# A change to a kernel

A Trainium2 kernel in raw Bass. Each change is traced through the code before it is run; then its result is given, and at the end why.

## The inputs

The reference program's inputs, by name, type and shape:

~~~text
L0_attn_x: float32 [8, 256, 128]
L0_attn_in_w: float32 [256, 128]
L0_attn_in_b: float32 [256]
L0_attn_conv_w: float32 [256, 1, 4]
L0_attn_conv_b: float32 [256]
L0_attn_xp_w: float32 [32, 256]
L0_attn_xp_b: float32 [32]
L0_attn_out_w: float32 [128, 16]
L0_attn_out_b: float32 [128]
L0_ffn_w1_w: float32 [512, 128]
L0_ffn_w1_s: float32 [512]
L0_ffn_w2_w: float32 [512, 128]
L0_ffn_w2_s: float32 [512]
L0_ffn_h1_w: float32 [512, 512]
L0_ffn_h1_s: float32 [512]
L0_ffn_h2_w: float32 [512, 512]
L0_ffn_h2_s: float32 [512]
L0_ffn_w3_w: float32 [128, 512]
L0_ffn_w3_s: float32 [128]
L1_attn_wq: float32 [128, 1024]
L1_attn_wk: float32 [128, 1024]
L1_attn_wv: float32 [128, 1024]
L1_attn_wo: float32 [1024, 128]
L1_attn_W1: float32 [16, 64, 64]
L1_attn_b1: float32 [16, 1, 64]
L1_attn_theta: float32 [16, 64, 1]
L1_attn_theta_bias: float32 [16, 1, 1]
L1_attn_alpha: float32 [64]
L1_attn_gamma: float32 [16, 1, 64]
L1_attn_beta: float32 [16, 1, 64]
L1_ffn_gate_w: float32 [8, 128]
L1_ffn_gate_b: float32 [8]
L1_ffn_w1: float32 [8, 128, 512]
L1_ffn_b1: float32 [8, 512]
L1_ffn_w2: float32 [8, 512, 128]
L1_ffn_b2: float32 [8, 128]
L1_ffn_sw1: float32 [128, 512]
L1_ffn_sb1: float32 [512]
L1_ffn_sw2: float32 [512, 128]
L1_ffn_sb2: float32 [128]
~~~

## The kernel

This version passes the check below. Parts that the changes do not touch are left out, as marked.

~~~python
from contextlib import ExitStack
import concourse.bass as bass
from concourse import mybir
F32 = mybir.dt.float32
F32R = mybir.dt.float32r
U32 = mybir.dt.uint32
ALU = mybir.AluOpType
ACT = mybir.ActivationFunctionType
AX_X = mybir.AxisListType.X
P = 128
BATCH, SEQ, D = 8, 256, 128
TOK = BATCH * SEQ
NB = 512
NBLK = TOK // NB
BPB = NB // SEQ
HID = 512
KC = HID // P
DI, NST, TAPS = 256, 16, 4
DC = DI // P
PAD = TAPS - 1
NH, HD, CH = 16, 64, 64
NCH = SEQ // CH
NQ = NH // 2
QD = NQ * HD
EXP = 8
NE = EXP + 1
NT = TOK // P
QUADS = 10
HALF = 32
SLOTS = QUADS * 4 * P
# ... lines 31 to 40 left out
M_CENTER, M_MEAN, M_NEG, M_IDENT = range(4)
class Signal:
    def __init__(self, sem, per):
        self.sem, self.per = sem, per
    def at(self, i, k):
        return i * self.per + (k + self.per)
    def before(self, i, k):
        return i * self.per + k
def build(nc, a, out):
    with ExitStack() as ctx:
        def sb(name, shape, dt=F32):
            return ctx.enter_context(nc.sbuf_tensor(name, shape, dt))
        def sem(name):
            return ctx.enter_context(nc.semaphore(name))
# ... lines 55 to 60 left out
        xn = sb("xn", [P, TOK])
        mats = sb("mats", [P, 4 * P])
        cols = sb("cols", [P, NCOLS])
        def mat(n):
            return mats[:, n * P:(n + 1) * P]
# ... lines 66 to 72 left out
        wq = sb("wq", [P, 2, NH * HD], F32R)
        wk = sb("wk", [P, 2, NH * HD], F32R)
        wt = sb("wt", [P, 2, NH * HD], F32R)
        sw1 = sb("sw1", [P, 2, HID], F32R)
        xb_s = sb("xb_s", [P, 2, NB], F32R)
        shift = sb("shift", [HALF + 1, NH * HD], F32R)
        both = sb("both", [HALF + 1, P], F32R)
        wo = sb("wo", [P, NQ, D])
        sw2 = sb("sw2", [P, KC, D])
        wtile = sb("wtile", [P, 3, 2, HID])
# ... lines 83 to 89 stand in the diff
        tile_e = sb("tile_e", [P, QUADS * 4], U32)
        mb2 = sb("mb2", [EXP, D])
        gw = sb("gw", [P, NH + EXP])
        w_th, gate_w = gw[:, 0:NH], gw[:, NH:NH + EXP]
        wqo = sb("wqo", [P, D])
# ... lines 95 to 101 stand in the diff
            used[0] += n
            assert used[0] <= 12288
            return work[:, used[0] - n:used[0]]
        hpad = cut(DC * BPB * (PAD + SEQ)).rearrange("p (c b s) -> p c b s", c=DC, b=BPB)
        conv = cut(DC * NB).rearrange("p (c n) -> p c n", c=DC)
        hs = cut(DC * NB).rearrange("p (c n) -> p c n", c=DC)
        u0 = cut(KC * NB).rearrange("p (c n) -> p c n", c=KC)
        g1 = cut(KC * NB).rearrange("p (c n) -> p c n", c=KC)
        g2 = u0
        ssm = cut(5 * NB).rearrange("p (c n) -> p c n", c=5)
        res = cut(NB)
# ... lines 113 to 116 left out
        xqT = cut(NQ * NB).rearrange("p (q n) -> p q n", q=NQ)
        hid = cut(KC * NB).rearrange("p (f n) -> p f n", f=KC)
        hidt = cut(2 * KC * P).rearrange("p (b f t) -> p b f t", b=2, f=KC)
        combT = l0[0:EXP, 5 * NH * HD:5 * NH * HD + NB]
        xh, gx, eg, esum, ktok = (l0[:, n * NH * HD:(n + 1) * NH * HD] for n in range(5))
# ... lines 122 to 150 left out
        rows, steps, ends, tiles, bases = (acc[:, 1536 + n:1536 + n + w] for n, w in (
# ... lines 152 to 154 left out
        share = small[:, 256:256 + 2 * NT]
        zeros = ybuf[:, 1, 0]
        ps = ctx.enter_context(nc.psum_tensor("ps", [P, 8 * NB], F32))
        def bank(n, rows=P, a0=0):
            return ps[a0:a0 + rows, n * NB:(n + 1) * NB]
# ... lines 160 to 163 left out
        ys_dram = nc.dram_tensor("ys_dram", (SLOTS, D), F32, kind="Internal").ap()
# ... lines 165 to 194 left out
            sem(n) for n in ("b_gate", "b_gz", "b_th", "b_idx", "b_comb", "b_ct", "b_ctc"))
        b_eta, c_st = sem("b_eta"), sem("c_st")
        b_xs = signal("b_xs", 2)
        x_st = sem("x_st")
        x_ld = sem("x_ld")
# ... lines 200 to 208 stand in the diff
        z_ve = signal("z_ve", 2 * NCH)
        z_r = signal("z_r", 2 * NCH)
        z_xh = signal("z_xh", 2 * NCH)
        z_eg = signal("z_eg", 2 * NCH)
        z_es = signal("z_es", 2 * NCH)
        q_pe = signal("q_pe", 2 * NCH)
        q_sq = signal("q_sq", 2 * NCH)
        q_ve = signal("q_ve", 2 * NCH)
        q_r = signal("q_r", 2 * NCH)
        q_n = signal("q_n", 2 * NCH)
        t_out = signal("t_out", 1)
        t_res = signal("t_res", 1)
        t_dma = sem("t_dma")
        b_step = sem("b_step")
        RING0 = 4
        ring = []
        def ring_pair(kind, i, c, who):
            ring.extend(((kind, i, (c, p)), who) for p in range(2))
        def ring_each(kind, i, who):
# ... lines 228 to 277 stand in the diff
        ring_no = {k: n for n, (k, _) in enumerate(ring)}
# ... lines 279 to 287 stand in the diff
            return t[:, :].rearrange("p (q h d) -> p h q d", h=2, d=HD)[:, p]
        def by_batch(t):
            return t.rearrange("p (b c k) -> p b c k", b=BPB, c=NCH)
        def by_chunk(t):
            return t.rearrange("p (c b k) -> p b c k", b=BPB, c=NCH)
        def over_d(t):
            return t.unsqueeze(2).to_broadcast([P, NQ, HD])
        def qd(t):
            return t.rearrange("p (q d) -> p q d", q=NQ)
        def blk(i):
            return bass.ds(i * NB, NB)
        block = ctx.enter_context(nc.Block())
        @block.sync
        def _(sp):
# ... lines 302 to 319 left out
            sp.dma_start(e_init[:, :], a["e_init"]).then_inc(ld_c, 16)
            sp.dma_start(wo[:, :, :], a["wo"]).then_inc(ld_c, 16)
            sp.dma_start(gg[:, :], a["gamma_row"].partition_broadcast(P)).then_inc(ld_c, 16)
            sp.dma_start(gb[:, :], a["beta_row"].partition_broadcast(P)).then_inc(ld_c, 16)
            sp.dma_start(wqT, a["wqT"]).then_inc(ld_c, 16)
            sp.dma_start(wkT, a["wkT"]).then_inc(ld_c, 16)
            sp.dma_start(sw2[:, :, :], a["mw2"][:, EXP * KC:, :]).then_inc(ld_m, 16)
            sp.dma_start(sw1_f, a["mw1"][:, EXP, :]).then_inc(ld_s, 16)
            sp.wait_ge(zeroed, 1)
            sp.dma_start(xs_dram.rearrange("(t p) d -> p t d", p=P),
                         zeros.unsqueeze(1).to_broadcast([P, SLOTS // P, D])).then_inc(z_st, 16)
# ... lines 331 to 336 left out
            def comb_of(i):
                if i:
                    sp.wait_ge(t_out.sem, t_out.at(i - 1, 1))
                sp.dma_start(combT[:, :].rearrange("e (j t) -> e j t", t=P),
                             comb_by_e[:, i * NCH:(i + 1) * NCH, :]).then_inc(b_cld.sem, 16)
            def slots_in(n):
                if n >= 2:
                    sp.wait_ge(r_act, taken_no["qt", n - 2, 0])
                sp.dma_start(xg[:, n % 2], xs_dram[n * 4 * P:(n + 1) * 4 * P].rearrange("(t p) d -> p t d", p=P))\
# ... lines 346 to 352 stand in the diff
                             a["mw2"].rearrange("p (e k) d -> p e k d", k=KC)[:, bass.ds(e, 1)]).then_inc(w_ld[k % 3], 16)
            comb_of(0)
            sp.wait_ge(b_bias, 1)
            sp.wait_ge(x_st, NBLK * 16)
            sp.dma_start(acc[:, :], x_dram).then_inc(x_ld, 16)
            sp.wait_ge(b_tile, 1)
            sp.wait_ge(x_sc, 2 * NT * 16)
# ... lines 360 to 362 left out
            slots_in(1)
            for k in range(4 * QUADS):
                n = k // 4
                if k + 3 < 4 * QUADS:
                    weights_in(k + 3)
# ... lines 368 to 381 stand in the diff
        def _(pool):
            pool.memset(eps_ln[:, 0:1], LN_EPS).then_inc(eps_set, 1)
            pool.memset(eps_ln[:, 1:2], TTT_EPS).then_inc(eps_set, 1)
            pool.memset(hpad[:, :, :, 0:PAD], 0.0).then_inc(pads_set, 1)
            pool.memset(small[:, 384:400], -0.5).then_inc(eps_set, 1)
# ... lines 387 to 394 left out
            done = [0]
            def step(ins):
                done[0] += 1
                ins.then_inc(p_pool, 1)
                pool.wait_ge(p_pool, done[0])
# ... lines 400 to 419 left out
            def split_tokens(i):
                pool.tensor_copy(xb_s[:, 0], xn[:, i * NB:(i + 1) * NB]).then_inc(b_xs.sem, 1)
# ... lines 422 to 424 left out
            def query_deviations(i, c):
                for p in range(2):
                    pool.wait_ge(q_ve.sem, q_ve.at(i, 2 * c + p + 1))
                    pool.tensor_tensor(small[:, 240 + 8 * p:248 + 8 * p], small[:, 224 + 8 * p:232 + 8 * p],
                                       small[:, 384:392], ALU.pow).then_inc(q_r.sem, 1)
            moved = {"out": 0, "in": 0}
            def scatter_rows(count):
                for _ in range(count):
                    s, j = divmod(moved["out"], NT)
                    moved["out"] += 1
                    if s == 0 and j == 0:
                        pool.wait_ge(z_st, 16)
                        pool.wait_ge(b_pos, 1)
                        pool.wait_ge(r_act, taken_no["x", 0, 3])
                    pool.indirect_dma_start(xs_dram, bass.IndirectOffsetOnAxis(
                        ap=pos[:, s * NT + j:s * NT + j + 1], axis=0), xtok[:, j, :], None).then_inc(x_sc, 16)
            def gather_rows(count):
                for _ in range(count):
                    b, k = divmod(moved["in"], 8)
                    moved["in"] += 1
                    at = (k % 2) * NT + b * 4 + k // 2
# ... lines 446 to 460 stand in the diff
                for c in range(NCH):
                    for p in range(2):
# ... lines 463 to 473 stand in the diff
        def _(pe):
            def layernorm(turn):
                base = turn * NBLK
                with pe.Fori(0, NBLK) as i:
                    pe.matmul(ps[:, bass.ds(i * 2 * NB, NB)], mat(M_CENTER), x_sb[:, blk(i)],
                              start=True, stop=True).then_inc(ln_centred, 1)
                for i in range(NBLK):
                    pe.wait_ge(ln_sq, i + base + 1)
                    for j in range(NB // P):
                        mm = pe.matmul(ps[:, bass.ds(i * 2 * NB + (NB + j), 1)],
                                       lsq[:, bass.ds(i * NB + j * P, P)], mats[:, M_MEAN * P:M_MEAN * P + 1],
                                       start=True, stop=True)
                    mm.then_inc(ln_var, 1)
# ... lines 487 to 494 left out
            with pe.Fori(0, NBLK) as i:
                for m in range(DC):
                    pe.wait_ge(a_g2.sem, a_g2.before(i, 2 + m + 1))
# ... lines 498 to 512 left out
                for k in range(KC):
                    pe.wait_ge(a_u.sem, a_u.at(i, k + 1))
                    for m in range(KC):
                        mm = pe.matmul(bank(2 + m), h1[:, k, m * P:(m + 1) * P], u0[:, k],
# ... lines 517 to 519 left out
                for k in range(KC):
                    pe.wait_ge(a_g1.sem, a_g1.at(i, k + 1))
                    for m in range(KC):
                        mm = pe.matmul(bank((6 + m) % 8), h2[:, k, m * P:(m + 1) * P], g1[:, k],
# ... lines 524 to 543 left out
            for q in range(NQ):
                mm = pe.matmul(bank(7)[:, NH:2 * NH].rearrange("p (h q) -> p q h", h=2)[:, q],
# ... lines 546 to 554 left out
            def free(kind, i, which):
                n = ring_no[kind, i, which]
                if n >= 3:
                    k, who = ring[n - 3]
                    pe.wait_ge(who, taken_no[k])
                return bank(ring_bank((kind, i, which)))
            def product(to, left, right, closed=True):
                for n, (l, r) in enumerate(((0, 0), (1, 0), (0, 1))):
                    mm = pe.matmul(to, left(l), right(r), start=(n == 0), stop=(closed and n == 2))
                return mm
            def project_keys(i):
                pe.wait_ge(b_xs.sem, b_xs.at(i, 2))
                for q in range(NQ):
                    product(free("k", i, q), lambda s: wk[:, s, q * P:(q + 1) * P],
                            lambda s: xb_s[:, s]).then_inc(r_pe, 1)
            def project_queries(i):
                for q in range(NQ):
                    product(free("q", i, q), lambda s: wq[:, s, q * P:(q + 1) * P],
                            lambda s: xb_s[:, s]).then_inc(r_pe, 1)
            def project_targets(i, c):
                for p in range(2):
                    to = free("t", i, (c, p))
                    product(to, lambda s: xb_s[:, s, c * P:(c + 1) * P], lambda s: by_parity(wt[:, s], p), False)
                    pe.matmul(to, both[:, :], by_parity(shift, p), start=False, stop=True).then_inc(r_pe, 1)
            def turn(kind, i, c, pair):
                for s in range(2):
                    to = free(kind, i, (c, s))
                    for n in range(4):
                        mm = pe.transpose(to[:, n * P:(n + 1) * P], pair(4 * s + n), mat(M_IDENT))
                    mm.then_inc(r_pe, 1)
# ... lines 585 to 589 left out
            def shared_up(i):
                for f in range(KC):
                    product(free("su", i, f), lambda s: sw1[:, s, f * P:(f + 1) * P],
                            lambda s: xb_s[:, s]).then_inc(r_pe, 1)
            def slots_turned(n):
                pe.wait_ge(xg_ld[n % 2], 16 * (n // 2 + 1))
                to = free("qt", n, 0)
# ... lines 597 to 638 stand in the diff
                    for q in range(NQ):
                        for b in range(BPB):
                            r = slice(64 * p, 64 * p + 64)
                            at = (to + p) * NB + q * HD
                            fr = c * P + b * CH
# ... lines 644 to 696 stand in the diff
            mm.then_inc(b_gate, 1)
            for g in range(4):
                to = free("x", 0, g)
                for n in range(4):
                    mm = pe.transpose(to[:, n * P:(n + 1) * P], xn[:, (4 * g + n) * P:(4 * g + n + 1) * P],
                                      mat(M_IDENT))
                mm.then_inc(r_pe, 1)
# ... lines 704 to 706 left out
            pe.transpose(ps[:, NB:NB + P], comb_all, mat(M_IDENT)).then_inc(b_ct, 1)
            pe.wait_ge(b_mask, 1)
            pe.matmul(bank(2)[:, 0:P], lower, mask, start=True, stop=False)
            pe.matmul(bank(2)[:, 0:P], all_ones, ahead, start=False, stop=True)
            pe.matmul(bank(2)[:, P:P + EXP], all_ones, within.rearrange("p (e j) -> p e j", e=EXP)[:, :, NT - 1],
# ... lines 712 to 781 stand in the diff
                base = turn * NBLK
                with act.Fori(0, NBLK) as i:
                    act.wait_ge(ln_centred, i + base + 1)
                    act.activation(lsq[:, blk(i)], ps[:, bass.ds(i * 2 * NB, NB)],
                                   ACT.Square).then_inc(ln_sq, 1)
                with act.Fori(0, NBLK) as i:
                    act.wait_ge(ln_var, i + base + 1)
                    act.activation(dev[:, bass.ds(i * 4, 4)], ps[:, bass.ds(i * 2 * NB + NB, 4)],
                                   ACT.Sqrt, bias=eps_ln[:, 0:1]).then_inc(ln_sd, 1)
                with act.Fori(0, NBLK) as i:
                    act.wait_ge(ln_bc, i + base + 1)
                    act.activation(lsq[:, blk(i)], ps[:, bass.ds(i * 2 * NB + NB, NB)],
                                   ACT.Copy).then_inc(ln_rb, 1)
# ... lines 795 to 798 left out
            with act.Fori(0, NBLK) as i:
                for m in range(DC):
                    act.wait_ge(a_in.sem, a_in.at(i, m + 1))
                    act.wait_ge(a_conv.sem, a_conv.before(i, m + 1))
                    act.activation(hpad[:, m, :, PAD:PAD + SEQ], bank(m).rearrange("p (b s) -> p b s", b=BPB),
                                   ACT.Identity, bias=col("in_b", m)).then_inc(a_pad.sem, 1)
                for m in range(KC):
                    act.wait_ge(a_w12.sem, a_w12.at(i, m + 1))
                    if m == 0:
                        act.wait_ge(a_w3.sem, a_w3.before(i, 1))
                    act.activation(u0[:, m], bank((2 + 2 * m) % 8), ACT.Silu,
                                   scale=col("w1_s", m)).then_inc(a_silu.sem, 1)
# ... lines 811 to 829 left out
            def take(kind, i, which):
                act.wait_ge(r_pe, ring_no[kind, i, which] + 1)
                return bank(ring_bank((kind, i, which)))
            def keys_in(i):
                for q in range(NQ):
                    src = take("k", i, q)
# ... lines 836 to 838 left out
            def queries_in(i):
                for q in range(NQ):
                    src = take("q", i, q)
                    act.wait_ge(t_out.sem, t_out.before(i, 1))
                    act.activation(xqT[:, q], src, ACT.Copy).then_inc(r_act, 1)
            def keys_by_token(i, c):
                for p in range(2):
                    src = take("kt", i, (c, p))
                    if c or i:
                        act.wait_ge(r_pe, ring_no["w", i if c else i - 1, ((c or NCH) - 1, 1)] + 1)
                    act.activation(ktok[:, p * QD:(p + 1) * QD], src, ACT.Copy).then_inc(r_act, 1)
            def queries_turned(i, c):
                for s in range(2):
                    act.activation(xqT[:, 4 * s:4 * s + 4, c * P:(c + 1) * P],
                                   take("v", i, (c, s)).rearrange("p (q t) -> p q t", q=4),
                                   ACT.Copy).then_inc(r_act, 1)
            def key_squares(i, c):
                for p in range(2):
                    act.wait_ge(z_pe.sem, z_pe.at(i, 2 * c + p + 1))
                    act.wait_ge(z_eg.sem, z_eg.at(i, 2 * c) if c else z_eg.before(i, 2 * NCH))
                    act.activation(sq[:, p * QD:(p + 1) * QD], bank(p), ACT.Square).then_inc(z_sq.sem, 1)
            def query_squares(i, c):
                for p in range(2):
                    act.wait_ge(q_pe.sem, q_pe.at(i, 2 * c + p + 1))
                    act.activation(sq2[:, p * QD:(p + 1) * QD], bank(2 + p), ACT.Square)\
                        .then_inc(q_sq.sem, 1)
            def shared_gelus(i):
                act.wait_ge(t_out.sem, t_out.before(i, 1))
                for f in range(KC):
                    act.activation(hid[:, f], take("su", i, f), ACT.Gelu,
                                   bias=col("b1", EXP * KC + f)).then_inc(r_act, 1)
# ... lines 870 to 899 stand in the diff
                    src = take("t", i, (c, p))
                    if c >= 2:
                        act.wait_ge(z_eg.sem, z_eg.at(i, 2 * c - 2))
                    else:
                        act.wait_ge(z_eg.sem, z_eg.before(i, 2 * NCH - 2 + 2 * c))
                    act.activation(ttok[:, c % 2, p * QD:(p + 1) * QD], src, ACT.Copy).then_inc(r_act, 1)
            act.wait_ge(b_gz, 1)
            act.activation(route, route, ACT.Tanh, scale=0.5).then_inc(b_th, 1)
# ... lines 908 to 937 stand in the diff
                targets_in(i, 2)
                key_squares(i, 2)
# ... lines 940 to 969 stand in the diff
            def layernorm(turn):
                base = turn * NBLK
                with dve.Fori(0, NBLK) as i:
                    dve.wait_ge(ln_sd, i + base + 1)
                    d = dev[:, bass.ds(i * 4, 4)]
                    dve.reciprocal(d, d).then_inc(ln_rs, 1)
                    dve.wait_ge(ln_rs, i + base + 1)
                    for j in range(NB // P):
                        ins = ts(lsq[:, bass.ds(i * NB + j * P, P)], mat(M_IDENT), dev[:, bass.ds(i * 4 + j, 1)],
                                 float(P), ALU.mult, ALU.mult)
                    ins.then_inc(ln_dg, 1)
# ... lines 981 to 991 left out
            with dve.Fori(0, NBLK) as i:
# ... lines 993 to 996 left out
                for m in range(DC):
# ... lines 998 to 1001 left out
                    for t in range(1, TAPS):
                        dve.wait_ge(a_step, i * (DC * (TAPS - 1)) + (m * (TAPS - 1) + t))
                        ins = stt(o, hpad[:, m, :, t:t + SEQ], col("conv_w", m * TAPS + t), o, ALU.mult, ALU.add)
# ... lines 1005 to 1069 left out
            def take(kind, i, which):
                dve.wait_ge(r_pe, ring_no[kind, i, which] + 1)
                return bank(ring_bank((kind, i, which)))
# ... lines 1073 to 1098 left out
            def add_routed(i):
                dve.wait_ge(f_pe, i + 1)
                dve.wait_ge(t_res.sem, t_res.at(i, 1))
                o = by_batch(acc[:, i * NB:(i + 1) * NB])
                tt(o, by_chunk(bank(7)), o, ALU.add).then_inc(f_res, 1)
# ... lines 1104 to 1240 left out
            def tile_tables():
# ... lines 1242 to 1253 left out
                for f in range(KC):
                    ins = tt(t4[:, :, f], by_tile(matched),
                             col("b1", 0, EXP * KC).rearrange("p (e f) -> p f e", f=KC)[:, f].unsqueeze(1)
                             .to_broadcast([P, 4 * QUADS, EXP]), ALU.mult)
                link(ins)
                dve.tensor_reduce(b1t[:, :], table.rearrange("p (t e) -> p t e", e=EXP), AX_X, ALU.add)\
                    .then_inc(b_bias, 1)
            key_variances(0, 0)
            for i in range(NBLK):
                for c in range(NCH):
                    past = (i, c - 1) if c else (i - 1, NCH - 1)
                    older = (i, c - 2) if c >= 2 else (i - 1, NCH - 2 + c)
                    if older[0] >= 0:
                        normalise_queries(*older)
# ... lines 1268 to 1273 stand in the diff
                    if past[0] >= 0 and c < NCH - 1:
# ... lines 1275 to 1282 stand in the diff
            query_variances(NBLK - 1, 3)
# ... lines 1284 to 1290 stand in the diff
    from concourse.bass_utils import run_bass_kernel_spmd as run
    v = {k: np.ascontiguousarray(x) for k, x in v.items()}
    def A(n):
        return v["L0_attn_" + n]
    def M(n):
# ... lines 1296 to 1325 left out
        at, n = COLS[name]
# ... lines 1327 to 1336 left out
    e_init = np.zeros((P, NH * HD), f)
    e_init[0] = e_init[64] = T("b1").reshape(NH * HD)
# ... lines 1339 to 1362 left out
~~~

## The check

Each version is built for the chip and then run in the instruction-level simulator with its race detector on. The run must end, and the outputs must be finite and agree with the reference within bounds. A version can fail by a data race, a semaphore race, a deadlock, NaN or inf, wrong values, a read of memory that it has not written, or a refusal by the build. The simulator fills memory that was never written with NaN and refuses most reads of bytes that still belong to an earlier tile.

## Change 1, to the kernel above

~~~diff
--- before.py
+++ after.py
@@ -83,7 +83,7 @@
         xg = sb("xg", [P, 2, 4, D])
         xgT = sb("xgT", [P, 2, NB])
         ybuf = sb("ybuf", [P, 2, 4, D])
-        got = sb("got", [P, 2, 8, D])
+        got = sb("got", [P, NBLK, 8, D])
         acc = sb("acc", [P, TOK])
         b1t = sb("b1t", [P, QUADS * 4 * KC])
         pos = sb("pos", [P, 2 * NT], U32)
@@ -95,7 +95,7 @@
         w_init = sb("w_init", [P, QD])
         e_init = sb("e_init", [P, NH * HD])
         gg = sb("gg", [P, NH * HD])
-        gb = sb("gb", [P, NH * HD])
+        gb = got[:, 0].rearrange("p k d -> p (k d)")
         work = sb("work", [P, 12288])
         used = [0]
         def cut(n):
@@ -200,9 +200,9 @@
         b_cld = signal("b_cld", 16)
         b_mask, b_rank, b_pos, b_tile, b_bias = (sem(n) for n in ("b_mask", "b_rank", "b_pos", "b_tile", "b_bias"))
         zeroed, z_st = sem("zeroed"), sem("z_st")
-        x_sc, g_ld = sem("x_sc"), [sem("g_ld0"), sem("g_ld1")]
+        x_sc, g_ld = sem("x_sc"), [sem("g_ld" + str(b)) for b in range(NBLK)]
         xg_ld, w_ld, y_st = ([sem(n + str(m)) for m in range(k)] for n, k in (("xg_ld", 2), ("w_ld", 3), ("y_st", 2)))
-        d_pe, y_ev, g_sc, f_pe, f_res = (sem(n) for n in ("d_pe", "y_ev", "g_sc", "f_pe", "f_res"))
+        g_sc, f_pe, f_res = (sem(n) for n in ("g_sc", "f_pe", "f_res"))
         r_pe, r_act, r_dve = sem("r_pe"), sem("r_act"), sem("r_dve")
         z_pe = signal("z_pe", 2 * NCH)
         z_sq = signal("z_sq", 2 * NCH)
@@ -228,50 +228,63 @@
             ring.extend(((kind, i, q), who) for q in range(NQ))
         def ring_shared(i):
             ring.extend((("su", i, f), r_act) for f in range(KC))
-        def ring_quad(n):
-            ring.append((("qt", n, 0), r_act))
-        def ring_tiles(n, *which):
-            ring.extend((("mu", n, t), r_act) for t in which)
-        def quads(i):
-            return range(5 * i - 5, 5 * i) if 0 < i < NBLK - 1 else ()
+        TILES = 4 * QUADS
+        STEPS = {(0, 3): 5, (1, 0): 5, (1, 1): 2, (1, 2): 6, (1, 3): 5,
+                 (2, 0): 5, (2, 1): 2, (2, 2): 6, (2, 3): 5, (3, 0): 1}
+        assert sum(STEPS.values()) == TILES + 2
+        def steps_before(i, c):
+            return sum(n for at, n in STEPS.items() if at < (i, c))
+        def steps_of(i, c, a, z):
+            n, at = STEPS.get((i, c), 0), steps_before(i, c)
+            return range(at + min(a, n), at + min(z, n))
+        def ring_tiles(steps):
+            for k in steps:
+                if k == 0:
+                    ring.append((("qt", 0, 0), r_act))
+                if k >= 2:
+                    ring.append((("y", k - 2, 0), r_act))
+                if (k + 1) % 4 == 0 and k + 1 < TILES:
+                    ring.append((("qt", (k + 1) // 4, 0), r_act))
+                if k < TILES:
+                    ring.append((("mu", k, 0), r_act))
         ring.extend((("x", 0, g), r_act) for g in range(4))
         ring_each("k", 0, r_act)
         ring_pair("t", 0, 0, r_act)
         for i in range(NBLK):
-            qs = quads(i)
             ring_pair("kt", i, 0, r_act)
             if i:
                 ring_pair("v", i - 1, 2, r_act)
+            ring_tiles(steps_of(i, 0, 0, 3))
             ring_pair("t", i, 1, r_act)
             if i == 0:
                 ring_shared(0)
-            if qs:
-                ring_quad(qs[0])
-                ring_tiles(qs[0], 0, 1, 2, 3)
+            ring_tiles(steps_of(i, 0, 3, 9))
             ring_pair("w", i, 0, r_dve)
             ring_pair("kt", i, 1, r_act)
             if i:
                 ring_pair("v", i - 1, 3, r_act)
+            ring_tiles(steps_of(i, 1, 0, 1))
             ring_each("q", i, r_act)
+            ring_tiles(steps_of(i, 1, 1, 9))
             ring_pair("t", i, 2, r_act)
             ring_pair("w", i, 1, r_dve)
             ring_pair("kt", i, 2, r_act)
             if i:
                 ring_shared(i)
+            ring_tiles(steps_of(i, 2, 0, 1))
             ring_pair("v", i, 0, r_act)
-            for n in qs[1:3]:
-                ring_quad(n)
-                ring_tiles(n, 0, 1, 2, 3)
+            ring_tiles(steps_of(i, 2, 1, 4))
             ring_pair("t", i, 3, r_act)
+            ring_tiles(steps_of(i, 2, 4, 9))
             ring_pair("w", i, 2, r_dve)
             ring_pair("kt", i, 3, r_act)
             ring_pair("v", i, 1, r_act)
-            for n in qs[3:5]:
-                ring_quad(n)
-                ring_tiles(n, 0, 1, 2, 3)
+            ring_tiles(steps_of(i, 3, 0, 3))
             if i + 1 < NBLK:
                 ring_each("k", i + 1, r_act)
+                ring_tiles(steps_of(i, 3, 3, 4))
                 ring_pair("t", i + 1, 0, r_act)
+            ring_tiles(steps_of(i, 3, 4, 9))
             ring_pair("w", i, 3, r_dve)
         ring_pair("v", NBLK - 1, 2, r_act)
         ring_pair("v", NBLK - 1, 3, r_act)
@@ -279,9 +292,7 @@
         taken_no = {}
         for s in (r_act, r_dve):
             taken_no.update({k: n + 1 for n, k in enumerate(k for k, who in ring if who is s)})
-        bank7 = [("y", 0), ("out", 0), *(("y", n) for n in range(1, 6)), ("out", 1),
-                 *(("y", n) for n in range(6, QUADS)), ("out", 2), ("fin", 0), ("fin", 1), ("fin", 2),
-                 ("out", 3), ("fin", 3)]
+        bank7 = [("out", 0), ("out", 1), ("out", 2), ("fin", 0), ("fin", 1), ("fin", 2), ("out", 3)]
         def ring_bank(key):
             return RING0 + ring_no[key] % 3
         def by_parity(t, p):
@@ -346,7 +357,7 @@
                     .then_inc(xg_ld[n % 2], 16)
             def weights_in(k):
                 if k >= 3:
-                    sp.wait_ge(d_pe, k - 2)
+                    sp.wait_ge(r_pe, ring_no["y", k - 3, 0] + 1)
                 e = sp.value_load(tile_e[0:1, k:k + 1], min_val=0, max_val=EXP - 1)
                 sp.dma_start(wtile[:, k % 3, 0], a["mw1"][:, bass.ds(e, 1), :]).then_inc(w_ld[k % 3], 16)
                 sp.dma_start(wtile[:, k % 3, 1].rearrange("p (k d) -> p k d", d=D),
@@ -368,14 +379,17 @@
                 if k % 4 == 0 and n + 2 < QUADS:
                     slots_in(n + 2)
                 if k % 4 == 3:
-                    sp.wait_ge(y_ev, n + 1)
+                    sp.wait_ge(r_act, taken_no["y", 4 * n + 3, 0])
                     sp.dma_start(ys_dram[n * 4 * P:(n + 1) * 4 * P].rearrange("(t p) d -> p t d", p=P),
                                  ybuf[:, n % 2]).then_inc(y_st[n % 2], 16)
-                    if n in (0, 5):
-                        comb_of(1 if n == 0 else 2)
+                    if n in (3, 7):
+                        comb_of(1 if n == 3 else 2)
             comb_of(3)
             for i in range(NBLK):
-                sp.wait_ge(f_res, i + 1)
+                if i + 1 < NBLK:
+                    sp.wait_ge(f_res, i + 1)
+                else:
+                    sp.wait_ge(t_res.sem, t_res.at(i, 1))
                 sp.dma_start(out[:, i * NB:(i + 1) * NB], acc[:, i * NB:(i + 1) * NB]).then_inc(t_dma, 16)
             sp.wait_ge(t_dma, NBLK * 16)
         @block.gpsimd
@@ -446,15 +460,13 @@
                     if k == 0 and b == 0:
                         for n in range(2):
                             pool.wait_ge(y_st[n], QUADS // 2 * 16)
-                    if k == 0 and b >= 2:
-                        pool.wait_ge(f_pe, b - 1)
-                    pool.indirect_dma_start(got[:, b % 2, k, :], None, ys_dram, bass.IndirectOffsetOnAxis(
-                        ap=pos[:, at:at + 1], axis=0)).then_inc(g_ld[b % 2], 16)
-            def rows(i, count):
+                    pool.indirect_dma_start(got[:, b, k, :], None, ys_dram, bass.IndirectOffsetOnAxis(
+                        ap=pos[:, at:at + 1], axis=0)).then_inc(g_ld[b], 16)
+            def rows(i, c):
                 if i == 0:
-                    scatter_rows(min(count, 2 * NT - moved["out"]))
+                    scatter_rows((12, 12, 8, 0)[c])
                 if i == NBLK - 1:
-                    gather_rows(8)
+                    gather_rows((0, 12, 12, 8)[c])
             pool.wait_ge(ln_out.sem, ln_out.at(2 * NBLK - 1, 1))
             split_tokens(0)
             for i in range(NBLK):
@@ -463,11 +475,13 @@
                         pool.wait_ge(z_ve.sem, z_ve.at(i, 2 * c + p + 1))
                         pool.tensor_tensor(small[:, 16 + 8 * p:24 + 8 * p], small[:, 8 * p:8 * p + 8],
                                            small[:, 384:392], ALU.pow).then_inc(z_r.sem, 1)
-                    rows(i, 10)
+                    if c == NCH - 1:
+                        query_deviations(i, c - 1)
+                    rows(i, c)
                     if c == NCH - 2 and i + 1 < NBLK:
                         pool.wait_ge(r_pe, ring_no["t", i, (NCH - 1, 1)] + 1)
                         split_tokens(i + 1)
-                    if c or i:
+                    if c < NCH - 1 and (c or i):
                         query_deviations(*((i, c - 1) if c else (i - 1, NCH - 1)))
             query_deviations(NBLK - 1, NCH - 1)
         @block.tensor
@@ -597,42 +611,41 @@
                 for t in range(4):
                     mm = pe.transpose(to[:, t * P:(t + 1) * P], xg[:, n % 2, t], mat(M_IDENT))
                 mm.then_inc(r_pe, 1)
-            def tiles_up(n, *which):
-                for t in which:
-                    k = 4 * n + t
-                    pe.wait_ge(r_act, taken_no["qt", n, 0])
-                    pe.wait_ge(w_ld[k % 3], 32 * (k // 3 + 1))
-                    to = free("mu", n, t)
-                    for f in range(KC):
-                        mm = pe.matmul(to[:, f * P:(f + 1) * P], wtile[:, k % 3, 0, f * P:(f + 1) * P],
-                                       xgT[:, n % 2, t * P:(t + 1) * P], start=True, stop=True)
-                    mm.then_inc(r_pe, 1)
-            def tiles_down(n, *which):
-                for t in which:
-                    k = 4 * n + t
-                    if t == 0:
-                        bank7_free("y", n)
-                    pe.wait_ge(r_act, taken_no["mu", n, t])
-                    for f in range(KC):
-                        mm = pe.matmul(bank(7)[:, t * P:(t + 1) * P], hidt[:, k % 2, f],
-                                       wtile[:, k % 3, 1, f * P:(f + 1) * P], start=(f == 0), stop=(f == KC - 1))
-                    mm.then_inc(d_pe, 1)
+            def tile_up(k):
+                n, t = divmod(k, 4)
+                pe.wait_ge(r_act, taken_no["qt", n, 0])
+                pe.wait_ge(w_ld[k % 3], 32 * (k // 3 + 1))
+                to = free("mu", k, 0)
+                for f in range(KC):
+                    mm = pe.matmul(to[:, f * P:(f + 1) * P], wtile[:, k % 3, 0, f * P:(f + 1) * P],
+                                   xgT[:, n % 2, t * P:(t + 1) * P], start=True, stop=True)
+                mm.then_inc(r_pe, 1)
+            def tile_down(k):
+                pe.wait_ge(r_act, taken_no["mu", k, 0])
+                to = free("y", k, 0)
+                for f in range(KC):
+                    mm = pe.matmul(to[:, 0:P], hidt[:, k % 2, f], wtile[:, k % 3, 1, f * P:(f + 1) * P],
+                                   start=(f == 0), stop=(f == KC - 1))
+                mm.then_inc(r_pe, 1)
+            def tiles(steps):
+                for k in steps:
+                    if k == 0:
+                        slots_turned(0)
+                    if k >= 2:
+                        tile_down(k - 2)
+                    if (k + 1) % 4 == 0 and k + 1 < TILES:
+                        slots_turned((k + 1) // 4)
+                    if k < TILES:
+                        tile_up(k)
             def bank7_free(kind, n):
                 at = bank7.index((kind, n))
                 if at:
                     who, k = bank7[at - 1]
-                    if who == "y":
-                        pe.wait_ge(y_ev, k + 1)
-                    elif who == "out":
+                    if who == "out":
                         pe.wait_ge(t_res.sem, t_res.at(k, 1))
                     else:
                         pe.wait_ge(f_res, k + 1)
             def through(to, x, w, i, c, done, first):
-                for p in range(2):
-                    if not first:
-                        pe.wait_ge(z_es.sem, z_es.at(i, 2 * c + p + 1) if done is q_pe else z_es.at(i, 2 * c + p - 1))
-                    pe.matmul(bank(to + p), mat(M_NEG), by_parity(e_init if first else esum, p), start=True, stop=False,
-                              skip_group_check=True)
                 if not first:
                     pe.wait_ge(r_dve, taken_no["w", i, (c if done is q_pe else c - 1, 1)])
                 for p in range(2):
@@ -644,53 +657,67 @@
                             mm = pe.matmul(ps[64 * b:64 * b + 64, at:at + HD], x[r, q, fr:fr + CH],
                                            w(r, b, q), start=False, stop=True, skip_group_check=True)
                     mm.then_inc(done.sem, 1)
+            def key_bias(i, c, p):
+                if c:
+                    pe.wait_ge(z_es.sem, z_es.at(i, 2 * c + p - 1))
+                else:
+                    pe.wait_ge(z_xh.sem, z_xh.before(i, 2 * NCH))
+                pe.matmul(bank(p), mat(M_NEG), by_parity(esum if c else e_init, p), start=True, stop=False,
+                          skip_group_check=True)
             def keys_through(i, c):
                 if c:
                     through(0, xkT, lambda r, b, q: wst[r, b, q * HD:(q + 1) * HD], i, c, z_pe, False)
                 else:
                     pe.wait_ge(r_act, taken_no["k", i, NQ - 1])
-                    pe.wait_ge(z_xh.sem, z_xh.before(i, 2 * NCH))
                     through(0, xkT, lambda r, b, q: w_init[r, q * HD:(q + 1) * HD], i, c, z_pe, True)
             def queries_through(i, c):
                 pe.wait_ge(q_n.sem, q_n.at(i, 2 * c) if c else q_n.before(i, 2 * NCH))
                 if c == 0:
                     pe.wait_ge(r_act, taken_no["q", i, NQ - 1])
+                pe.wait_ge(z_es.sem, z_es.at(i, 2 * c + 2))
+                for p in range(2):
+                    pe.matmul(bank(2 + p), mat(M_NEG), by_parity(esum, p), start=True, stop=False,
+                              skip_group_check=True)
                 through(2, xqT, lambda r, b, q: wst[r, b, q * HD:(q + 1) * HD], i, c, q_pe, False)
             def updates(i, c):
                 pe.wait_ge(r_act, taken_no["kt", i, (c, 1)])
                 to = [free("w", i, (c, b)) for b in range(BPB)]
-                for p in range(2):
-                    pe.wait_ge(z_eg.sem, z_eg.at(i, 2 * c + p + 1))
-                    for b in range(BPB):
-                        for q in range(NQ):
+                pe.wait_ge(z_eg.sem, z_eg.at(i, 2 * c + 2))
+                for b in range(BPB):
+                    for q in range(NQ):
+                        for p in range(2):
                             r = slice(64 * b, 64 * b + 64)
                             nat = slice((2 * q + p) * HD, (2 * q + p + 1) * HD)
                             mm = pe.matmul(to[b][64 * p:64 * p + 64, q * HD:(q + 1) * HD],
                                            ktok[r, nat], eg[r, nat], start=True, stop=True,
                                            skip_group_check=True)
-                        if p:
-                            mm.then_inc(r_pe, 1)
+                    mm.then_inc(r_pe, 1)
             def project_out(i):
                 bank7_free("out", i)
                 pe.wait_ge(b_cld.sem, b_cld.at(i, 16))
                 pe.wait_ge(r_act, taken_no["su", i, KC - 1])
                 pe.wait_ge(ld_m, 16)
-                pe.matmul(bank(7), wqo[:, :], xn[:, i * NB:(i + 1) * NB], start=True, stop=False)
-                pe.matmul(bank(7), mb2[:, :], combT[:, :], start=False, stop=False)
+                pe.matmul(bank(7), wqo[:, :], xn[:, i * NB:(i + 1) * NB], start=True, stop=False, skip_group_check=True)
+                pe.matmul(bank(7), mb2[:, :], combT[:, :], start=False, stop=False, skip_group_check=True)
                 for f in range(KC):
-                    pe.matmul(bank(7), sw2[:, f], hid[:, f], start=False, stop=False)
-            def project_rest(i):
-                pe.wait_ge(r_act, taken_no["v", i, (NCH - 1, 1)])
+                    pe.matmul(bank(7), sw2[:, f], hid[:, f], start=False, stop=False, skip_group_check=True)
+            def project_rest(i, a, z):
+                pe.wait_ge(r_act, taken_no["v", i, (z - 1, 1)])
                 for q in range(NQ):
-                    mm = pe.matmul(bank(7), wo[:, q], xqT[:, q], start=False, stop=(q == NQ - 1))
-                mm.then_inc(t_out.sem, 1)
+                    mm = pe.matmul(bank(7)[:, a * P:z * P], wo[:, q], xqT[:, q, a * P:z * P], start=False,
+                                   stop=(q == NQ - 1),
+                                   skip_group_check=True)
+                if z == NCH:
+                    mm.then_inc(t_out.sem, 1)
+            def routed_rows(b, first):
+                pe.wait_ge(g_sc, b + 1)
+                for k in range(8):
+                    mm = pe.matmul(bank(7)[:, k // 2 * P:(k // 2 + 1) * P], got[:, b, k], mat(M_IDENT),
+                                   start=(first and k % 2 == 0), stop=(first and k % 2 == 1), skip_group_check=not first)
+                return mm
             def routed_out(b):
                 bank7_free("fin", b)
-                pe.wait_ge(g_sc, b + 1)
-                for k in range(8):
-                    mm = pe.matmul(bank(7)[:, k // 2 * P:(k // 2 + 1) * P], got[:, b % 2, k], mat(M_IDENT),
-                                   start=(k % 2 == 0), stop=(k % 2 == 1))
-                mm.then_inc(f_pe, 1)
+                routed_rows(b, True).then_inc(f_pe, 1)
             for j in range(NT):
                 mm = pe.matmul(ps[:, j * (NH + EXP):(j + 1) * (NH + EXP)], xn[:, j * P:(j + 1) * P], gw[:, :],
                                start=True, stop=True)
@@ -712,70 +739,76 @@
                       start=True, stop=True).then_inc(b_rank, 1)
             pe.wait_ge(b_gz, 1)
             pe.wait_ge(b_ctc, 1)
+            for p in range(2):
+                key_bias(0, 0, p)
             keys_through(0, 0)
-            def quad(n):
-                slots_turned(n)
-                tiles_up(n, 0, 1)
-                tiles_down(n, 0)
-                tiles_up(n, 2)
-                tiles_down(n, 1)
-                tiles_up(n, 3)
-                tiles_down(n, 2, 3)
+            def to_next(i, c):
+                key_bias(i, c + 1, 0)
+                updates(i, c)
+                key_bias(i, c + 1, 1)
+                keys_through(i, c + 1)
             for i in range(NBLK):
-                qs = quads(i)
                 turn_keys(i, 0)
                 if i:
                     turn_queries(i - 1, 2)
+                tiles(steps_of(i, 0, 0, 1))
+                if i:
                     queries_through(i - 1, NCH - 1)
+                tiles(steps_of(i, 0, 1, 3))
                 project_targets(i, 1)
                 if i == 0:
                     shared_up(0)
-                if qs:
-                    quad(qs[0])
+                tiles(steps_of(i, 0, 3, 9))
                 if i:
                     project_out(i - 1)
-                updates(i, 0)
-                keys_through(i, 1)
+                to_next(i, 0)
                 turn_keys(i, 1)
                 if i:
                     turn_queries(i - 1, 3)
-                    project_rest(i - 1)
+                tiles(steps_of(i, 1, 0, 1))
+                if i:
+                    project_rest(i - 1, 0, NCH)
                 project_queries(i)
+                tiles(steps_of(i, 1, 1, 9))
                 queries_through(i, 0)
                 project_targets(i, 2)
-                updates(i, 1)
-                keys_through(i, 2)
+                to_next(i, 1)
                 turn_keys(i, 2)
                 if i:
                     shared_up(i)
+                tiles(steps_of(i, 2, 0, 1))
                 turn_queries(i, 0)
                 queries_through(i, 1)
-                for n in qs[1:3]:
-                    quad(n)
+                tiles(steps_of(i, 2, 1, 4))
                 if i == NBLK - 1:
                     routed_out(0)
                 project_targets(i, 3)
-                updates(i, 2)
-                keys_through(i, 3)
+                tiles(steps_of(i, 2, 4, 9))
+                to_next(i, 2)
                 turn_keys(i, 3)
                 turn_queries(i, 1)
+                tiles(steps_of(i, 3, 0, 1))
                 queries_through(i, 2)
-                for n in qs[3:5]:
-                    quad(n)
+                tiles(steps_of(i, 3, 1, 3))
                 if i == NBLK - 1:
                     routed_out(1)
                 if i + 1 < NBLK:
                     project_keys(i + 1)
+                    tiles(steps_of(i, 3, 3, 4))
                     project_targets(i + 1, 0)
+                    for p in range(2):
+                        key_bias(i + 1, 0, p)
                     keys_through(i + 1, 0)
+                tiles(steps_of(i, 3, 4, 9))
                 updates(i, 3)
             turn_queries(NBLK - 1, 2)
             queries_through(NBLK - 1, 3)
             routed_out(2)
             project_out(NBLK - 1)
+            routed_rows(NBLK - 1, False)
+            project_rest(NBLK - 1, 0, 3)
             turn_queries(NBLK - 1, 3)
-            project_rest(NBLK - 1)
-            routed_out(NBLK - 1)
+            project_rest(NBLK - 1, 3, NCH)
         @block.scalar
         def _(act):
             def layernorm(turn):
@@ -870,30 +903,38 @@
             def slots_back(n):
                 src = take("qt", n, 0)
                 if n >= 2:
-                    act.wait_ge(r_pe, ring_no["mu", n - 2, 3] + 1)
+                    act.wait_ge(r_pe, ring_no["mu", 4 * n - 5, 0] + 1)
                 act.activation(xgT[:, n % 2], src, ACT.Copy).then_inc(r_act, 1)
-            def tile_gelus(n, *which):
-                for t in which:
-                    k = 4 * n + t
-                    src = take("mu", n, t)
+            def tile_gelus(k):
+                src = take("mu", k, 0)
+                if k == 0:
+                    act.wait_ge(b_bias, 1)
+                if k >= 2:
+                    act.wait_ge(r_pe, ring_no["y", k - 2, 0] + 1)
+                for f in range(KC):
+                    ins = act.activation(hidt[:, k % 2, f], src[:, f * P:(f + 1) * P], ACT.Gelu,
+                                         bias=b1t[:, k * KC + f:k * KC + f + 1])
+                ins.then_inc(r_act, 1)
+            def tile_back(k):
+                n, t = divmod(k, 4)
+                if n >= 2 and t == 0:
+                    act.wait_ge(y_st[n % 2], n // 2 * 16)
+                act.activation(ybuf[:, n % 2, t], take("y", k, 0)[:, 0:P], ACT.Copy).then_inc(r_act, 1)
+            def tiles(steps):
+                for k in steps:
                     if k == 0:
-                        act.wait_ge(b_bias, 1)
+                        slots_back(0)
                     if k >= 2:
-                        act.wait_ge(d_pe, k - 1)
-                    for f in range(KC):
-                        ins = act.activation(hidt[:, k % 2, f], src[:, f * P:(f + 1) * P], ACT.Gelu,
-                                             bias=b1t[:, k * KC + f:k * KC + f + 1])
-                    ins.then_inc(r_act, 1)
-            def tiles_back(n):
-                act.wait_ge(d_pe, 4 * n + 4)
-                if n >= 2:
-                    act.wait_ge(y_st[n % 2], n // 2 * 16)
-                act.activation(ybuf[:, n % 2].rearrange("p t d -> p (t d)"), bank(7), ACT.Copy).then_inc(y_ev, 1)
+                        tile_back(k - 2)
+                    if (k + 1) % 4 == 0 and k + 1 < TILES:
+                        slots_back((k + 1) // 4)
+                    if k < TILES:
+                        tile_gelus(k)
             def rows_scaled(b):
-                act.wait_ge(g_ld[b % 2], (b // 2 + 1) * 8 * 16)
+                act.wait_ge(g_ld[b], 8 * 16)
                 for k in range(8):
                     at = (k % 2) * NT + b * 4 + k // 2
-                    ins = act.activation(got[:, b % 2, k], got[:, b % 2, k], ACT.Identity, scale=share[:, at:at + 1])
+                    ins = act.activation(got[:, b, k], got[:, b, k], ACT.Identity, scale=share[:, at:at + 1])
                 ins.then_inc(g_sc, 1)
             def targets_in(i, c):
                 for p in range(2):
@@ -908,30 +949,29 @@
             for g in range(4):
                 act.activation(xtok[:, 4 * g:4 * g + 4].rearrange("p t d -> p (t d)"), take("x", 0, g),
                                ACT.Copy).then_inc(r_act, 1)
-            def quad(n):
-                slots_back(n)
-                tile_gelus(n, 0, 1, 2, 3)
-                tiles_back(n)
             keys_in(0)
             targets_in(0, 0)
             act.wait_ge(b_ctc, 1)
             key_squares(0, 0)
             for i in range(NBLK):
-                qs = quads(i)
                 keys_by_token(i, 0)
                 if i:
                     queries_turned(i - 1, 2)
+                tiles(steps_of(i, 0, 0, 1))
+                if i:
                     query_squares(i - 1, NCH - 1)
+                tiles(steps_of(i, 0, 1, 3))
                 targets_in(i, 1)
                 if i == 0:
                     shared_gelus(0)
-                if qs:
-                    quad(qs[0])
+                tiles(steps_of(i, 0, 3, 9))
                 key_squares(i, 1)
                 keys_by_token(i, 1)
                 if i:
                     queries_turned(i - 1, 3)
+                tiles(steps_of(i, 1, 0, 1))
                 queries_in(i)
+                tiles(steps_of(i, 1, 1, 9))
                 if i == 0:
                     act.wait_ge(c_st, 16)
                 query_squares(i, 0)
@@ -940,30 +980,33 @@
                 keys_by_token(i, 2)
                 if i:
                     shared_gelus(i)
+                tiles(steps_of(i, 2, 0, 1))
                 queries_turned(i, 0)
                 query_squares(i, 1)
-                for n in qs[1:3]:
-                    quad(n)
+                tiles(steps_of(i, 2, 1, 4))
                 if i == NBLK - 1:
                     rows_scaled(0)
                 targets_in(i, 3)
+                tiles(steps_of(i, 2, 4, 9))
                 key_squares(i, 3)
                 keys_by_token(i, 3)
                 queries_turned(i, 1)
+                tiles(steps_of(i, 3, 0, 1))
                 query_squares(i, 2)
-                for n in qs[3:5]:
-                    quad(n)
+                tiles(steps_of(i, 3, 1, 3))
                 if i == NBLK - 1:
                     rows_scaled(1)
                 if i + 1 < NBLK:
                     keys_in(i + 1)
+                    tiles(steps_of(i, 3, 3, 4))
                     targets_in(i + 1, 0)
                     key_squares(i + 1, 0)
+                tiles(steps_of(i, 3, 4, 9))
             queries_turned(NBLK - 1, 2)
             query_squares(NBLK - 1, 3)
             rows_scaled(2)
+            rows_scaled(3)
             queries_turned(NBLK - 1, 3)
-            rows_scaled(3)
         @block.vector
         def _(dve):
             tt, ts, stt = dve.tensor_tensor, dve.tensor_scalar, dve.scalar_tensor_tensor
@@ -1268,6 +1311,8 @@
                     gradients(i, c, past)
                     if i == 0 and c == 0:
                         tile_tables()
+                    if i == NBLK - 1 and c >= 2:
+                        add_routed(c - 2)
                     if c == NCH - 1 and i + 1 < NBLK:
                         key_variances(i + 1, 0)
                     weights(i, c)
@@ -1275,8 +1320,6 @@
                         query_variances(*past)
                     if c == 1 and i:
                         finish(i - 1)
-                    if i == NBLK - 1 and c >= 2:
-                        add_routed(c - 2)
                     if c < NCH - 1:
                         key_variances(i, c + 1)
             normalise_queries(NBLK - 1, 2)
@@ -1284,7 +1327,6 @@
             normalise_queries(NBLK - 1, 3)
             add_routed(2)
             finish(NBLK - 1)
-            add_routed(NBLK - 1)
 def kernel(**v):
     import numpy as np
     import concourse.bacc as bacc
~~~

### Trace

1. Diff inventory, in order.
- `got` grows to [P, 4, 8, D] and `gb` becomes a view of `got[:, 0]`.
- `g_ld` has four semaphores; `d_pe` and `y_ev` go.
- The ring gets per-tile entries `mu`, `y` and per-quad entries `qt` through `STEPS`. `bank7` shrinks to seven users.
- SP: `weights_in` waits on r_pe of `y`, stores wait on r_act of `y`, `comb_of` moves to n 3 and 7, and the last output waits on `t_res`.
- Pool: the f_pe wait goes, scatter runs 12/12/8/0 and gather 0/12/12/8. At c = 3 the query deviations come first.
- PE: `tile_up`, `tile_down`, `tiles`, `key_bias`, `to_next`, new loop order in `updates`, split `project_rest`, and `routed_rows` accumulating into bank 7.
- ACT: `tile_gelus`, `tile_back`, `tiles`, and `rows_scaled(3)` before the last turn.
- DVE: `add_routed(c - 2)` moves before `weights`, and the final `add_routed(3)` goes.

2. Shapes and space. `got[:, 0]` holds 8*128 = 1024 floats, and `gb` was NH*HD = 1024, so the view fits. `got` gains 8192 bytes per partition and `gb` returns 4096: net +4096. Several allocations are left out, so no total can be formed. Semaphore count: two removed, two added.

3. Is `gb` still read when gathers land in `got[:, 0]`? The gather starts at Pool (3,1), behind `y_st[n] >= 80` for both parities, very late. The readers of `gb` are left out. The printed `both`/`shift` matmul puts a constant row into targets, which would suit a setup-only use, but this cannot be proved.

4. Steps. The sum is 5+5+2+6+5+5+2+6+5+1 = 42 = TILES + 2. Ranges: (0,3) 0–4, (1,0) 5–9, (1,1) 10–11, (1,2) 12–17, (1,3) 18–22, (2,0) 23–27, (2,1) 28–29, (2,2) 30–35, (2,3) 36–40, (3,0) 41. Step 0 is qt0, mu0; step 3 is y1, qt1, mu3; step 41 is y39 only. The ring list, PE `tiles` and ACT `tiles` use the same order inside a step.

5. Do the three programs agree between steps? For block 1, ring: kt0, v(0,2), steps 5–7, t1, steps 8–9, w0, kt1, v(0,3), step 10, q, step 11, t2, w1, kt2, su, step 12, v0, steps 13–15, t3, steps 16–17, w2, kt3, v1, 18–20, k, 21, t, 22, w3. PE issues exactly this, with non-ring work between. ACT takes the same sequence without the w entries. The three-bank rotation therefore frees each bank in order.

6. Tile buffers. `weights_in(k)` fills slot k%3 after `ring_no["y", k - 3, 0] + 1`; tile k-3's second matmul is its last reader, so slot 0 for k = 3 waits on y0 at step 2, and mu3 is at step 3. `hidt[:, k % 2]` is rewritten after y(k-2). `xgT[:, n % 2]` waits on mu(4n-5); for n = 2 that is mu3, the last tile of quad 0. `ybuf` for n = 4 waits `y_st[0] >= 32`, quads 0 and 2. The zero source `ybuf[:, 1, 0]` was read by the DMA counted in `z_st`, which Pool awaits before scattering; SP awaits the scatter before slots. No reuse precedes its reader.

7. Can SP stall the tiles through `comb_of`? After n = 3 it waits `t_out.at(0, 1)`. The store needs y15, step 17 in (1,2), while `project_rest(0, 0, NCH)` is in (1,1). After n = 7, y31 is at step 33 in (2,2) and `t_out` of block 1 comes in (2,1). `project_out(1)` has finished with `combT` by then. `comb_of(3)` follows y39 and waits on block 2's output at (3,1). No cycle.

8. `slots_in(n + 2)` at k = 4n waits on qt(n); qt(n+2) is turned at step 4n+7, while SP at k = 4n needs only y(4n), step 4n+2. SP stays ahead.

9. Pool. Scatter totals 32 = 2*NT, gather 12+12+8 = 32. At (3,1) Pool waits for quad 9's store, which needs y39 at (3,0); the key powers of (3,1) are issued first. At (3,3) the deviations of (3,2) wait on `q_ve`, with the key powers of (3,3) already done. The query variances for c = 3 are not in the printed `c < NCH - 1` branch; `gradients` takes `past`, and its body is left out. `q_pe` for (3,2) comes from PE work ahead of anything Pool gates there.

10. `key_bias` before `updates`. For `to_next(i, c)`, p = 0 waits `z_es.at(i, 2c+1)`, the first sum of chunk c, the same count as before, and p = 1 the next. Does DVE need `updates(i, c)` before that sum? If `z_es` were raised in `weights`, PE would hang. The body is left out; the order `gradients`, then `weights` and the names xh, gx, eg, esum put the sum with the gradients. Bank 0 is only overwritten on the old condition. For a new block `z_xh.before(i, 8)` is the old wait, and at block 0 `b_ctc` still precedes.

11. `updates`: waiting for both `z_eg` halves is stronger. Bank `to[b]` receives only rows 64b..64b+63, so no two row tiles write one bank. r_pe rises once per b, in ring order.

12. Bank 7. Order is out0, out1, out2, fin0, fin1, fin2, out3. `fin 0` waits block 2's `t_res`, raised by `finish(2)` at DVE (3,1); PE reaches it at (3,2). `add_routed(0)` now stands before `weights(3, 2)`; PE issues `routed_out(0)` before `to_next(3, 2)`, and ACT scales before `targets_in(3, 3)`. `add_routed(1)` before `weights(3, 3)`: `routed_out(1)` precedes `updates(3, 3)`, and g_ld[1] is filled at Pool (3,2). Both close.

13. Last block accumulation. `project_out(3)` opens bank 7 with `start=True` over 512 columns. The Trainium skill's PSUM page says a later matmul without `first_mm` adds where the bits are set, so `routed_rows(3, False)` and both `project_rest` slices add. No start occurs between. Column tile k//2 matches xn's token tile. `t_out` rises only for z == 4, and `finish(3)` adds the whole bank.

14. Tail liveness: `routed_rows` needs g_sc 4; ACT scales 2 and 3 before turning v(3,3), and Pool's last gather needs only q_ve(3,2). `project_out(3)` needs f_res 3, given by `add_routed(2)` after `normalise_queries(3, 3)`, which needs nothing later from PE. SP's last store waits `t_res.at(3, 1)`; the others wait f_res 1, 2, 3.

15. xqT: `project_rest(3, 0, 3)` reads columns 0–383 after v(3,(2,1)); the later ACT write is columns 384–511. Disjoint.

16. Weighing. No printed line yields a fault. The riskiest new access is the gather into `got[:, 0]` over `gb`, whose readers are left out; next the `z_es` wait ahead of `updates`, resting on unseen DVE lines, and 4 KiB of growth. The forecast is that the version passes.

Verdict before the run: it passes the check (chance of passing: 80 in 100).

### Result

The version passed the check. It also gave the right result on a Trainium2 chip.

## Why change 1 passed

A near version deadlocked:

~~~text
DeadlockException: Deadlock detected!
simulate(): machine quiescent with 29 timeline(s) still parked — deadlock:
  core 0 I-1026: parked on SemWait { wait: SyncWait { sync_type: semaphore, id: 187, ant_name: Some("q_ve"), wait_mode: sem_ge_imm, wait_value: Some(15), wait_reg: None }, receive_overhead_ns: 35 }
  core 0 I-2381: parked on SemWait { wait: SyncWait { sync_type: semaphore, id: 168, ant_name: Some("w_ld1"), wait_mode: sem_ge_imm, wait_value: Some(96), wait_reg: None }, receive_overhead_ns: 12 }
[cut]
~~~

From that version to this one:

~~~diff
--- before.py
+++ after.py
@@ -383,6 +383,6 @@
                     sp.dma_start(ys_dram[n * 4 * P:(n + 1) * 4 * P].rearrange("(t p) d -> p t d", p=P),
                                  ybuf[:, n % 2]).then_inc(y_st[n % 2], 16)
-                    if n in (0, 4):
-                        comb_of(1 if n == 0 else 2)
+                    if n in (3, 7):
+                        comb_of(1 if n == 3 else 2)
             comb_of(3)
             for i in range(NBLK):
@@ -698,13 +698,14 @@
                 pe.wait_ge(r_act, taken_no["su", i, KC - 1])
                 pe.wait_ge(ld_m, 16)
-                pe.matmul(bank(7), wqo[:, :], xn[:, i * NB:(i + 1) * NB], start=True, stop=False)
-                pe.matmul(bank(7), mb2[:, :], combT[:, :], start=False, stop=False)
+                pe.matmul(bank(7), wqo[:, :], xn[:, i * NB:(i + 1) * NB], start=True, stop=False, skip_group_check=True)
+                pe.matmul(bank(7), mb2[:, :], combT[:, :], start=False, stop=False, skip_group_check=True)
                 for f in range(KC):
-                    pe.matmul(bank(7), sw2[:, f], hid[:, f], start=False, stop=False)
+                    pe.matmul(bank(7), sw2[:, f], hid[:, f], start=False, stop=False, skip_group_check=True)
             def project_rest(i, a, z):
                 pe.wait_ge(r_act, taken_no["v", i, (z - 1, 1)])
                 for q in range(NQ):
                     mm = pe.matmul(bank(7)[:, a * P:z * P], wo[:, q], xqT[:, q, a * P:z * P], start=False,
-                                   stop=(q == NQ - 1))
+                                   stop=(q == NQ - 1),
+                                   skip_group_check=True)
                 if z == NCH:
                     mm.then_inc(t_out.sem, 1)
@@ -713,5 +714,5 @@
                 for k in range(8):
                     mm = pe.matmul(bank(7)[:, k // 2 * P:(k // 2 + 1) * P], got[:, b, k], mat(M_IDENT),
-                                   start=(first and k % 2 == 0), stop=(first and k % 2 == 1))
+                                   start=(first and k % 2 == 0), stop=(first and k % 2 == 1), skip_group_check=not first)
                 return mm
             def routed_out(b):
~~~

The easiest place to break was `comb_of` on SP, which also feeds the weights. `comb_of(i)` waits on `t_out.at(i - 1, 1)`, and no later `weights_in` is issued until that wait is met.

The passing line is `if n in (3, 7):`. At n = 3, SP stands at k = 15 with weights issued through tile 18. The store needs y15 (step 17), while block 0's `t_out` comes from `project_rest` right after step 10. At n = 7, weights reach tile 34, and block 1's `t_out` follows step 28.

The near version had `if n in (0, 4):`. At n = 0, SP stands at k = 3 with weights only through tile 6, waiting for block 0's `t_out`. PE must first run step 7, where `tile_up(7)` waits on `w_ld[1]` for 32 * (7 // 3 + 1) = 96. That is the message's `w_ld1` wait of 96 in I-2381. The `q_ve` wait of 15 in I-1026 equals `q_ve.at(0, 7)`, Pool's wait for block 0's last chunk; it is likely a consequence, since PE is stopped before `updates(1, 0)`. The cut message does not show SP's wait.

The rule comes from the code: one in-order queue must not wait for an output whose producer still needs that queue's later loads. The near n = 4 would have closed a second cycle at tile 23 (not run).

The trace in hindsight. Step 7 decided it: it compares the steps of y15 and y31 with the places of `project_rest`, which is the real risk, though without naming the weights that the wait would hold back.

Step 11 is false: "Bank `to[b]` receives only rows 64b..64b+63". The output is `to[b][64 * p:64 * p + 64]`, so both halves of the bank are written; 64b is the operands' row range. Its conclusion holds within one call of `updates`, because there each bank receives products from row range b alone.

Step 3 (readers of `gb`), step 9 (query variances) and step 10 (`z_es` before `updates`) rested on left-out lines; the pass settles them for the simulator, and the chip run gave a right result. Step 16 ranked the `gb` alias first and omitted `comb_of`.

To carry over. When a load queue also waits for a result between loads, count the last load already issued at that wait and check that the result's producer needs none beyond it on its own in-order queue.
